# A change to a kernel

A Trainium2 kernel in raw Bass. Each change is traced through the code before it is run; then its result is given, and at the end why.

## The inputs

From the reference program:

~~~python
kernel_name = 'mk_flamingo_gated_d1_seqx_r4_7540d6'
~~~

The reference program's inputs, by name, type and shape:

~~~text
x: float32 [64, 128, 512]
ctx_512: float32 [64, 128, 128]
g_xattn: float32 [1]
g_ffn: float32 [1]
L0_ffn_Wr: float32 [512, 32]
L0_ffn_Wg: float32 [32, 512, 352]
L0_ffn_Wu: float32 [32, 512, 352]
L0_ffn_Wd: float32 [32, 352, 512]
L0_ffn_Wsg: float32 [512, 1408]
L0_ffn_Wsu: float32 [512, 1408]
L0_ffn_Wsd: float32 [1408, 512]
L0_ffn_Wse: float32 [512, 1]
~~~

## The kernel

This version passes the check below. Parts that the changes do not touch are left out, as marked.

~~~python
import concourse.bass as bass
from concourse import mybir
from contextlib import ExitStack
F32 = mybir.dt.float32
F32R = mybir.dt.float32r
U32 = mybir.dt.uint32
I32 = mybir.dt.int32
ALU = mybir.AluOpType
ACT = mybir.ActivationFunctionType
AX = mybir.AxisListType
NB, S, E = 64, 128, 512
NH, NKV, D = 32, 8, 16
G = NH // NKV
KC = E // 128
TOK = NB * S
NE, TOPK, CAP = 32, 4, 64
# ... lines 17 to 19 left out
NC = 4
# ... lines 21 to 23 left out
NPAIR = NE // 2
FEC = [(0, 128), (128, 128), (256, FE - 256)]
def wait(eng, sem, value):
    if not isinstance(value, int) or value > 0:
        eng.wait_ge(sem, value)
def alone(eng, sem):
    eng.sem_inc(sem, 1)
class Count:
    def __init__(self, sem):
        self.sem, self.at, self.base, self.turn = sem, 0, 0, 0
    def inc(self, ins, n=1):
        self.at += n
        ins.then_inc(self.sem, n)
    def value(self):
        return self.base + self.at + self.turn
    def wait(self, eng):
        eng.wait_ge(self.sem, self.value())
class Batch:
# ... lines 42 to 54 left out
    def par(self):
        return self.off % 2
    @property
    def ok(self):
        return not isinstance(self.pair, int) or 0 <= self.n < NB
def build(nc, x, ctx_in, g_xattn, g_ffn, Wr, Wg, Wu, Wd, Wsg, Wsu, Wsd, Wse, out):
    x_t = x
    out_rows = out.rearrange("b s e -> (b s) e")
    xn_dram = nc.dram_tensor("xn_rows", (TOK, E), F32, kind="Internal").ap()
    xT_dram = nc.dram_tensor("xn_cols", (KC, 128, TOK), F32, kind="Internal").ap()
    rw_dram = nc.dram_tensor("route_rows", (TOK, 2 * TOPK), F32, kind="Internal").ap()
    stack = ExitStack()
    with stack:
        def maker(scope):
            def sb(name, shape, dt=F32):
                return scope.enter_context(nc.sbuf_tensor(name, shape, dt))
            def ps(name, shape, dt=F32):
                return scope.enter_context(nc.psum_tensor(name, shape, dt))
            def sem(name):
                return scope.enter_context(nc.semaphore(name))
            return sb, ps, sem
        sb, _, sem = maker(stack)
        ident = sb("ident", [128, 128])
        tanh_x = sb("tanh_x", [128, 1])
        tanh_f = sb("tanh_f", [128, 1])
        slot_idx = sb("slot_idx", [128, NPAIR], U32)
        half_idx = sb("half_idx", [CAP, 2, NPAIR], U32)
        half_tok = sb("half_tok", [CAP, 2, NPAIR], U32)
        half_used = sb("half_used", [CAP, 2, NPAIR])
        gate_s = sb("gate_s", [128, NB])
        routing = stack.enter_context(ExitStack())
        sb, _, _ = maker(routing)
        top_val = sb("top_val", [128, NB * TOPK])
        top_idx = sb("top_idx", [128, NB * TOPK])
        gate_z = sb("gate_z", [128, NB])
        with ExitStack() as scope:
            sb, ps, sem = maker(scope)
            xs = [sb(f"xs{i}", [128, E]) for i in range(2)]
            xres = [sb(f"xres{i}", [128, E]) for i in range(2)]
            kv = [sb(f"kv{i}", [128, NKV * D]) for i in range(2)]
            vals = [sb(f"vals{i}", [128, NKV, 32]) for i in range(2)]
            ks = sb("ks", [128, NKV, 64])
            qraw = [sb(f"qraw{i}", [128, E]) for i in range(2)]
            qs = [sb(f"qs{i}", [128, NC, G, 2, 64]) for i in range(2)]
            qt = [sb(f"qt{i}", [128, NC, G * 128], F32R) for i in range(2)]
            kt = [sb(f"kt{i}", [128, NC, 2 * 128], F32R) for i in range(2)]
            probs = [sb(f"probs{i}", [128, 2 * 512]) for i in range(4)]
            ot_sb = [sb(f"ot_sb{i}", [128, 512]) for i in range(2)]
            o_sb = sb("o_sb", [128, E])
            rec = sb("rec", [128, 16])
            x2 = [sb(f"x2_{i}", [128, E]) for i in range(2)]
            xn = [sb(f"xn_{i}", [128, E]) for i in range(2)]
            xnT = [sb(f"xnT{i}", [128, KC, 128]) for i in range(2)]
            wr = sb("wr", [128, KC, NE + 1])
            negmax = [sb(f"negmax{i}", [128, 8]) for i in range(2)]
            mt = [sb(f"mt{i}", [8, 128], F32R) for i in range(2)]
            st1, st2 = sb("st1", [128, 6]), sb("st2", [128, 6])
            mv1 = [sb(f"mv1_{i}", [128, 2]) for i in range(2)]
            mv2 = [sb(f"mv2_{i}", [128, 2]) for i in range(2)]
            ve1, rs1 = sb("ve1", [128, 1]), sb("rs1", [128, 1])
            ve2, rs2 = sb("ve2", [128, 1]), sb("rs2", [128, 1])
            mhalf = sb("mhalf", [128, 1])
            lg = sb("lg", [128, NE + 1])
            v8 = sb("v8", [128, 8])
            i8 = sb("i8", [128, 8], U32)
            gx, gf = sb("gx", [128, 1]), sb("gf", [128, 1])
            p_max = ps("p_max", [128, 2, 512])
            p_exp = ps("p_exp", [128, 2, 512])
# ... lines 123 to 129 stand in the diff
            v_in = [sem(f"v_in{i}") for i in range(2)]
            mrow_in = [sem(f"mrow_in{i}") for i in range(2)]
            x2_out = [sem(f"x2_out{i}") for i in range(2)]
            xn_out = [sem(f"xn_out{i}") for i in range(2)]
            xnT_out = [sem(f"xnT_out{i}") for i in range(2)]
            wr_in, g_in = sem("wr_in"), sem("g_in")
            spare_d, spare_p, spare_s = sem("spare_d"), sem("spare_p"), sem("spare_s")
            consts, tanh_done = sem("consts"), sem("tanh_done")
            pads, id0 = sem("pads"), sem("id0")
            rs1_done, rs2_done, qraw_done = sem("rs1_done"), sem("rs2_done"), sem("qraw_done")
            top_done, kept = sem("top_done"), sem("kept")
            stat1, stat2 = sem("stat1"), sem("stat2")
            ks_done, qs_done, xn_done = sem("ks_done"), sem("qs_done"), sem("xn_done")
            pool_chain, dve_chain = sem("pool_chain"), sem("dve_chain")
            tq_mm, k_mm, p1_mm, p2_mm = sem("tq_mm"), sem("k_mm"), sem("p1_mm"), sem("p2_mm")
            pv_mm, ot_mm, mt_mm = sem("pv_mm"), sem("ot_mm"), sem("mt_mm")
            xnT_mm, lg_mm = sem("xnT_mm"), sem("lg_mm")
            max_done, exp_done, tq_done = sem("max_done"), sem("exp_done"), sem("tq_done")
            kt_done, pv_done, mt_done = sem("kt_done"), sem("pv_done"), sem("mt_done")
            ot_done, x2_done, xnT_done, lg_done = sem("ot_done"), sem("x2_done"), sem("xnT_done"), sem("lg_done")
            FIRST, LAST = 5, 61
            def iterations(eng, body, count=None):
                for b in range(FIRST):
                    body(Batch((b - 1) // 2, b - 2 * ((b - 1) // 2)))
                start = count.at if count else 0
                with eng.Fori((FIRST - 1) // 2, (LAST - 1) // 2) as pair:
                    if count:
                        count.turn = (pair - (FIRST - 1) // 2) * count.per_turn
                    body(Batch(pair, 1))
                    body(Batch(pair, 2))
                if count:
                    assert count.at - start == count.per_turn, count.at - start
                    count.turn = 0
                    count.at = start + count.per_turn * ((LAST - FIRST) // 2)
                for b in range(LAST, NB + 4):
                    body(Batch((b - 1) // 2, b - 2 * ((b - 1) // 2)))
            block = scope.enter_context(nc.Block())
            @block.sync
            def _(sp):
                sp.dma_start(wr[:, :, 0:NE], Wr.rearrange("(k p) e -> p k e", p=128)).then_inc(wr_in, 16)
                sp.dma_start(wr[:, :, NE:NE + 1], Wse.rearrange("(k p) e -> p k e", p=128),
                             allow_slow_non_contiguous=True).then_inc(wr_in, 16)
                sp.dma_start(gx[:, :], g_xattn.rearrange("(a n) -> a n", a=1).to_broadcast([128, 1])).then_inc(g_in, 16)
                sp.dma_start(gf[:, :], g_ffn.rearrange("(a n) -> a n", a=1).to_broadcast([128, 1])).then_inc(g_in, 16)
                def load_in(b):
                    wait(sp, qraw_done, b.n - 1)
                    sp.dma_start(xs[b.par][:, :], x_t[b.n]).then_inc(x_in[b.par], 16)
                    wait(sp, ks_done, b.n - 1)
                    sp.dma_start(kv[b.par][:, :], ctx_in[b.n]).then_inc(kv_in[b.par], 16)
                def body(B):
                    if isinstance(B.n, int) and B.n == 0:
                        load_in(B)
                        load_in(B + 1)
                        load_in(B + 2)
                    for c in range(NC):
                        m = (B - 1, 3) if c == 0 else (B, c - 1)
                        if m[0].ok:
                            b, cc = m
                            wait(sp, mt_done, 4 * b.n + cc + 1)
                            for g2 in range(2):
                                sp.dma_start(qt[b.par][64 * g2:64 * g2 + 1, cc, :].bitcast(F32),
                                             mt[cc % 2][4 * g2:4 * g2 + 4, :].bitcast(F32)).then_inc(mrow_in[cc % 2], 16)
                        if c == 0:
                            if (B - 1).ok:
                                wait(sp, x2_done, (B - 1).n - 1)
                                sp.dma_start(xres[(B - 1).par][:, :], x_t[(B - 1).n]).then_inc(xres_in[(B - 1).par], 16)
                            if (B - 3).ok:
                                b = B - 3
                                wait(sp, xn_done, b.n + 1)
                                sp.dma_start(xn_dram[bass.ts(b.n, 128), :], xn[b.par][:, :]).then_inc(xn_out[b.par], 16)
                        if c == 1:
                            if (B + 3).ok:
                                load_in(B + 3)
                            if B.ok:
# ... lines 204 to 206 left out
                                sp.dma_start(vals[B.par][:, :, 0:D], ctx_in[B.n].rearrange("t (g d) -> t g d", d=D)).then_inc(v_in[B.par], 16)
                            if (B - 3).ok:
                                b = B - 3
                                wait(sp, xnT_done, b.n + 1)
                                alone(sp, spare_s)
                                sp.dma_start(xT_dram[:, :, bass.ts(b.n, 128)].rearrange("k p t -> p k t"), xnT[b.par][:, :, :]).then_inc(xnT_out[b.par], 16)
                        if c == 2 and (B - 2).ok:
                            b = B - 2
                            wait(sp, x2_done, b.n + 1)
                            sp.dma_start(out_rows[bass.ts(b.n, 128), :], x2[b.par][:, :]).then_inc(x2_out[b.par], 16)
                iterations(sp, body)
                for s in (x2_out, xn_out, xnT_out):
                    for i in range(2):
                        sp.wait_ge(s[i], 16 * (NB // 2))
            @block.gpsimd
            def _(pool):
                nc.gpsimd.memset(ident[:, :], 0.0).then_inc(id0, 1)
                pool.wait_ge(id0, 1)
                nc.gpsimd.affine_select(out=ident[:, :], in_=ident[:, :], compare_op=ALU.not_equal, fill=1.0, base=0,
# ... lines 226 to 229 left out
                chain = Count(pool_chain)
                def inverse_root(b, stat, mv, ve, rs, used, done):
                    pool.wait_ge(stat, b.n + 1)
                    alone(pool, spare_p)
                    chain.inc(nc.gpsimd.tensor_scalar(ve[:, :], mv[b.par][:, 1:2], EPS, None, ALU.add))
                    chain.wait(pool)
                    wait(pool, used, b.n)
                    alone(pool, spare_p)
                    nc.gpsimd.tensor_tensor(rs[:, :], ve[:, :], mhalf[:, :], ALU.pow).then_inc(done, 1)
                def k_stacks(b):
                    pool.wait_ge(kv_in[b.par], 16 * (b.half + 1))
                    wait(pool, k_mm, b.n)
                    alone(pool, spare_p)
                    kin = kv[b.par][:, :].rearrange("p (g d) -> p g d", d=D)
                    nc.gpsimd.tensor_scalar(ks[:, :, 16:32].bitcast(F32R), kin, 1.0, 0.0, ALU.mult, ALU.add)
                    chain.inc(nc.gpsimd.tensor_scalar(ks[:, :, 48:64].bitcast(F32R), kin, 1.0, 0.0, ALU.mult, ALU.add))
                    chain.wait(pool)
                    nc.gpsimd.tensor_tensor(ks[:, :, 32:48], kin, ks[:, :, 16:32], ALU.subtract).then_inc(ks_done, 1)
                def q_stacks(b):
                    pool.wait_ge(qraw_done, b.n + 1)
                    wait(pool, tq_mm, 4 * (b.n - 1))
                    alone(pool, spare_p)
                    def stack(part, g2):
                        return qs[b.par][:, :, :, g2, 16 * part:16 * part + 16]
                    def heads(g2):
                        return qraw[b.par][:, :].rearrange("p (c g i d) -> p c g i d", g=2, i=G, d=D)[:, :, g2, :, :]
                    for part in (1, 2):
                        for g2 in range(2):
                            last = nc.gpsimd.tensor_scalar(stack(part, g2).bitcast(F32R), heads(g2), 1.0, 0.0, ALU.mult, ALU.add)
                    chain.inc(last)
                    chain.wait(pool)
                    for g2 in range(2):
                        last = nc.gpsimd.tensor_tensor(stack(3, g2), heads(g2), stack(1, g2), ALU.subtract)
                    last.then_inc(qs_done, 1)
                def body(B):
                    if isinstance(B.n, int) and B.n == 0:
                        inverse_root(B, stat1, mv1, ve1, rs1, qraw_done, rs1_done)
                        k_stacks(B)
                        q_stacks(B)
                        inverse_root(B + 1, stat1, mv1, ve1, rs1, qraw_done, rs1_done)
                    if (B + 1).ok:
                        k_stacks(B + 1)
                        q_stacks(B + 1)
                    if (B + 2).ok:
                        inverse_root(B + 2, stat1, mv1, ve1, rs1, qraw_done, rs1_done)
                    if (B - 2).ok:
                        inverse_root(B - 2, stat2, mv2, ve2, rs2, xn_done, rs2_done)
                    b = B - 4
                    if b.ok:
                        pool.wait_ge(top_done, b.n + 1)
                        alone(pool, spare_p)
                        nc.gpsimd.tensor_copy(top_val[:, bass.ts(b.n, TOPK)], v8[:, 0:TOPK])
                        nc.gpsimd.tensor_copy(gate_z[:, bass.ts(b.n, 1)], lg[:, NE:NE + 1])
                        nc.gpsimd.tensor_copy(top_idx[:, bass.ts(b.n, TOPK)], i8[:, 0:TOPK]).then_inc(kept, 1)
                chain.per_turn = 2 * (1 + 1 + 1 + 1)
                iterations(pool, body, chain)
            @block.scalar
            def _(act):
                act.wait_ge(g_in, 32)
                nc.scalar.activation(tanh_x[:, :], gx[:, :], ACT.Tanh).then_inc(tanh_done, 1)
                nc.scalar.activation(tanh_f[:, :], gf[:, :], ACT.Tanh).then_inc(tanh_done, 1)
                act.wait_ge(pads, 8)
# ... lines 292 to 299 stand in the diff
                    wait(act, p2_mm, 4 * (b.n - 2) + c + 1)
                    nc.scalar.activation(qt[b.par][:, c, :], p_tq[:, :], ACT.Copy).then_inc(tq_done, 1)
                def pv_evac(b, s):
                    act.wait_ge(pv_mm, 2 * b.n + s + 1)
                    wait(act, ot_mm, 2 * (b.n - 1) + s + 1)
                    nc.scalar.activation(ot_sb[s][:, :], p_pv[:, :], ACT.Copy).then_inc(pv_done, 1)
                def body(B):
                    if isinstance(B.n, int) and B.n == 0:
                        k_evac(B)
                        q_evac(B, 0)
                    for c in range(NC):
                        b = B - 1
                        if b.ok:
                            act.wait_ge(p2_mm, 4 * b.n + c + 1)
# ... lines 314 to 325 stand in the diff
                            pv_evac(B - 1, 0)
                        if c == 3 and (B + 1).ok:
                            k_evac(B + 1)
                        if c < 3 and B.ok:
                            q_evac(B, c + 1)
                        if c == 3 and (B + 1).ok:
                            q_evac(B + 1, 0)
                        b, cc = (B - 1, 3) if c == 0 else (B, c - 1)
# ... lines 334 to 340 stand in the diff
                for i in range(2):
                    nc.vector.memset(vals[i][:, :, 16:32], 0.0).then_inc(pads, 1)
                dve.wait_ge(pads, 2)
                for i in range(2):
                    nc.vector.memset(vals[i][:, :, 16:17], 1.0).then_inc(pads, 1)
                for i in range(2):
                    nc.vector.memset(qs[i][:, :, :, :, 0:16], 0.0).then_inc(pads, 1)
                nc.vector.memset(kt[0][:, :, :].bitcast(F32), 0.0)
                nc.vector.memset(kt[1][:, :, :].bitcast(F32), 0.0).then_inc(pads, 1)
                nc.vector.memset(ks[:, :, 0:16], 0.0).then_inc(dve_chain, 1)
                chain = Count(dve_chain)
                chain.at = 1
                chain.wait(dve)
                nc.vector.memset(ks[:, :, 0:1], 1.0).then_inc(pads, 1)
                dve.wait_ge(consts, 1)
                dve.wait_ge(tanh_done, 2)
                def stats(b, source, st, mv, done):
                    chain.inc(nc.vector.bn_stats(st[:, :], source))
                    chain.wait(dve)
                    alone(dve, spare_d)
                    nc.vector.bn_aggr(mv[b.par][:, :], st[:, :]).then_inc(done, 1)
                def stats_x(b):
                    dve.wait_ge(x_in[b.par], 16 * (b.half + 1))
                    stats(b, xs[b.par][:, :], st1, mv1, stat1)
                def layer_norm(b, source, mv, rs, ready, target, done):
                    dve.wait_ge(ready, b.n + 1)
                    nc.vector.tensor_scalar(target[b.par][:, :], source[b.par][:, :], mv[b.par][:, 0:1], rs[:, 0:1],
                                            ALU.subtract, ALU.mult).then_inc(done, 1)
                def norm_x(b):
                    wait(dve, qs_done, b.n - 1)
                    layer_norm(b, xs, mv1, rs1, rs1_done, qraw, qraw_done)
                def normalise(b, s):
                    dve.wait_ge(ot_mm, 2 * b.n + s + 1)
                    v = p_ot[:, :].rearrange("p (i q r) -> p i q r", i=G, q=4)
                    chain.inc(nc.vector.reciprocal(rec[:, :].rearrange("p (i q) -> p i q", i=G), v[:, :, :, D]))
                    chain.wait(dve)
                    if s == 0:
                        wait(dve, x2_done, b.n)
                    ov = o_sb[:, 256 * s:256 * s + 256].rearrange("p (q i d) -> p i q d", q=4, i=G)
                    rv = rec[:, :].rearrange("p (i q) -> p i q", i=G).unsqueeze(3).to_broadcast([128, G, 4, D])
                    nc.vector.tensor_tensor(ov, v[:, :, :, 0:D], rv, ALU.mult).then_inc(ot_done, 1)
                def body(B):
                    if isinstance(B.n, int) and B.n == 0:
                        stats_x(B)
# ... lines 385 to 395 stand in the diff
                            nc.vector.tensor_reduce(negmax[c % 2][:, :].rearrange("p (g i) -> p i g", i=G),
                                                    p_max[:, :, :].rearrange("p a (h g t) -> p (a h) g t", g=2, t=128),
                                                    AX.X, ALU.max, negate=True).then_inc(max_done, 1)
                        if c == 0:
                            if (B + 1).ok:
# ... lines 401 to 416 stand in the diff
                            dve.wait_ge(xres_in[b.par], 16 * (b.half + 1))
                            wait(dve, x2_out[b.par], 16 * b.half)
                            nc.vector.scalar_tensor_tensor(x2[b.par][:, :], o_sb[:, :], tanh_x[:, 0:1], xres[b.par][:, :],
# ... lines 420 to 432 stand in the diff
            def _(pe):
                pe.wait_ge(consts, 1)
                pe.wait_ge(wr_in, 32)
                pe.wait_ge(pads, 8)
# ... lines 437 to 445 stand in the diff
                    wait(pe, tq_done, 4 * b.n + c)
                    for i in range(G):
                        last = tr(p_tq[:, 128 * i:128 * i + 128], qs[b.par][:, c, i, :, :].rearrange("p g r -> p (g r)"), ident[:, :])
                    last.then_inc(tq_mm, 1)
                def pv(b, s):
                    pe.wait_ge(exp_done, 4 * b.n + 2 * s + 2)
# ... lines 452 to 457 stand in the diff
                                  probs[2 * s + q // 2][:, 512 * (q % 2):512 * (q % 2) + 512], start=True, stop=True)
                    last.then_inc(pv_mm, 1)
# ... lines 460 to 465 stand in the diff
                def body(B):
                    if isinstance(B.n, int) and B.n == 0:
                        k_cols(B)
                        q_cols(B, 0)
                    for c in range(NC):
                        b = B - 1
                        if b.ok:
                            pe.wait_ge(mrow_in[c % 2], 32 * (2 * b.n + c // 2 + 1))
                            wait(pe, exp_done, 4 * b.n + c)
                            for g2 in range(2):
# ... lines 476 to 507 stand in the diff
                        if c == 3 and (B + 1).ok:
                            q_cols(B + 1, 0)
                        if B.ok:
                            pe.wait_ge(tq_done, 4 * B.n + c + 1)
                            pe.wait_ge(kt_done, B.n + 1)
                            wait(pe, max_done, 4 * B.n + c)
                            for i in range(G):
                                last = mm(p_max[:, i // 2, 256 * (i % 2):256 * (i % 2) + 256], qt[B.par][:, c, 128 * i:128 * i + 128],
                                          kt[B.par][:, c, :], start=True, stop=True)
                            last.then_inc(p1_mm, 1)
                        b, cc = (B - 1, 3) if c == 0 else (B, c - 1)
# ... lines 519 to 529 stand in the diff
            sb, ps, sem = maker(scope)
            WORK = 2048
            chosen = sb("chosen", [128, NB, NE])
            eq = sb("eq", [128, NB, NE])
            iota_e = sb("iota_e", [128, NE])
            key_of = sb("key_of", [128, WORK])
            keys = sb("keys", [128, WORK])
            first = sb("first", [128, CAP])
            merge = sb("merge", [NE, 4 * CAP])
            firsts = sb("firsts", [NE, CAP])
            toks = sb("toks", [NE, CAP])
            halves = sb("halves", [CAP, 2, NPAIR])
            dv = sb("dv", [128, NB, TOPK])
            wsum, wrec = sb("wsum", [128, NB]), sb("wrec", [128, NB])
            route = sb("route", [128, NB, 2 * TOPK])
            zc, ez, ez1, sg = sb("zc", [128, NB]), sb("ez", [128, NB]), sb("ez1", [128, NB]), sb("sg", [128, NB])
            p_key = ps("p_key", [128, 4, 512])
            p_tok = ps("p_tok", [128, 512])
            chosen_done = sem("chosen_done")
            iota_done, key_mm, tok_mm, toks_done = sem("iota_done"), sem("key_mm"), sem("tok_mm"), sem("toks_done")
            dv_done, ew_done, route_done, route_out, seq = sem("dv_done"), sem("ew_done"), sem("route_done"), sem("route_out"), sem("r_seq")
            block = scope.enter_context(nc.Block())
            @block.gpsimd
            def _(pool):
                nc.gpsimd.iota(iota_e[:, :], pattern=[[1, NE]], base=0, channel_multiplier=0,
                               allow_small_or_imprecise_dtypes=True).then_inc(iota_done, 1)
                pool.wait_ge(iota_done, 1)
                for q in range(4):
                    nc.gpsimd.iota(key_of[32 * q:32 * q + 32, :], pattern=[[-4 * S, NB // 4], [-1, S]], base=TOK - S * q,
                                   channel_multiplier=0, allow_small_or_imprecise_dtypes=True).then_inc(iota_done, 1)
            @block.tensor
            def _(pe):
                pe.wait_ge(chosen_done, 1)
                for b in range(NB // 4):
                    last = nc.tensor.transpose(p_key[:, b // 4, 128 * (b % 4):128 * (b % 4) + 128],
                                               chosen[:, 4 * b:4 * b + 4, :].rearrange("p q e -> p (q e)"), ident[:, :])
                last.then_inc(key_mm, 1)
                pe.wait_ge(toks_done, 1)
                nc.tensor.transpose(p_tok[0:CAP, 0:NE], toks[:, :], ident[0:NE, 0:NE]).then_inc(tok_mm, 1)
            @block.scalar
            def _(act):
                act.wait_ge(dv_done, 1)
                nc.scalar.activation(route[:, :, TOPK:2 * TOPK], dv[:, :, :], ACT.Exp).then_inc(ew_done, 1)
                nc.scalar.activation(ez[:, :], zc[:, :], ACT.Exp, scale=-1.0).then_inc(ew_done, 1)
            @block.vector
            def _(dve):
                chain = Count(seq)
                def link(ins):
                    chain.inc(ins)
                    chain.wait(dve)
                dve.wait_ge(iota_done, 1)
                ti = top_idx[:, :].rearrange("p (b k) -> p b k", k=TOPK)
                for k in range(TOPK):
                    target = chosen if k == 0 else eq
                    link(nc.vector.tensor_tensor(target[:, :, :], iota_e[:, :].unsqueeze(1).to_broadcast([128, NB, NE]),
                                                 ti[:, :, k:k + 1].to_broadcast([128, NB, NE]), ALU.is_equal))
                    if k:
                        link(nc.vector.tensor_tensor(chosen[:, :, :], chosen[:, :, :], eq[:, :, :], ALU.add))
                dve.drain()
                dve.sem_inc(chosen_done, 1)
                nc.vector.tensor_scalar(zc[:, :], gate_z[:, :], -87.0, None, ALU.max)
                tv = top_val[:, :].rearrange("p (b k) -> p b k", k=TOPK)
                nc.vector.tensor_tensor(dv[:, :, :], tv, tv[:, :, 0:1].to_broadcast([128, NB, TOPK]), ALU.subtract).then_inc(dv_done, 1)
# ... lines 593 to 596 left out
                nc.vector.tensor_tensor(route[:, :, TOPK:2 * TOPK], route[:, :, TOPK:2 * TOPK],
                                        wrec[:, :].unsqueeze(2).to_broadcast([128, NB, TOPK]), ALU.mult).then_inc(route_done, 1)
# ... lines 599 to 608 left out
                for q in range(4):
                    chain.inc(nc.vector.tensor_copy(merge[:, CAP * q:CAP * q + CAP], first[32 * q:32 * q + 32, :]))
                chain.wait(dve)
# ... lines 612 to 617 left out
                pt = p_tok[0:CAP, 0:NE].rearrange("c (i h) -> c h i", h=2)
# ... lines 619 to 630 left out
        with ExitStack() as scope:
            sb, ps, sem = maker(scope)
            wgu_h = sb("wgu_h", [128, 2, KC, FS], F32R)
            wgu_l = sb("wgu_l", [128, 2, KC, FS], F32R)
            wd_h = sb("wd_h", [128, FC, E], F32R)
            wd_l = sb("wd_l", [128, FC, E], F32R)
            xraw = sb("xraw", [128, KC, TILE])
            xh = sb("xh", [128, KC, TILE], F32R)
            xl = sb("xl", [128, KC, TILE], F32R)
# ... lines 640 to 643 left out
            ew = sb("ew", [128, 2 * 2 * KC * FE])
            egu = ew[:, :].rearrange("p (h w k f) -> p h w k f", h=2, w=2, k=KC)
            edn = ew[:, 0:2 * 3 * E].rearrange("p (h c n) -> p h c n", h=2, c=3)
            xe = sb("xe", [128, E])
            xeT = sb("xeT", [128, KC, 128])
# ... lines 649 to 656 left out
            rwg = sb("rwg", [CAP, NE, 2 * TOPK])
            gidx = [sb(f"gidx{i}", [CAP, 1], U32) for i in range(4)]
            e_of = sb("e_of", [CAP, NE])
            weq = ehT[0:CAP, 0, :].rearrange("p (e k) -> p e k", k=TOPK)
            w_slot = sb("w_slot", [CAP, 2, NPAIR])
            acc = ps("acc", [128, TB, 512])
            p_g, p_u = ps("p_g", [128, 512]), ps("p_u", [128, 512])
            p_x, p_y = ps("p_x", [128, 512]), ps("p_y", [128, 512])
# ... lines 665 to 680 left out
            for w, src in enumerate((Wsg, Wsu)):
                for k in range(KC):
# ... lines 683 to 692 left out
            def _(sp):
# ... lines 694 to 708 left out
                def body(i, last):
                    if not last:
                        sp.wait_ge(xlo_done, KC * i + KC)
# ... lines 712 to 724 left out
                    alone(sp, spare_s2)
# ... lines 726 to 729 left out
            def _(pool):
                nc.gpsimd.memset(eo[:, :], 0.0).then_inc(eo_zero, 1)
                nc.gpsimd.iota(e_of[:, :], pattern=[[1, NE]], base=0, channel_multiplier=0,
                               allow_small_or_imprecise_dtypes=True).then_inc(eof_set, 1)
                for e in range(NE):
# ... lines 735 to 741 left out
                with pool.Fori(0, NT) as i:
                    pool.wait_ge(xeT_mm, i)
                    pool.wait_ge(eo_done, 2 * i)
                    alone(pool, spare_p2)
# ... lines 746 to 750 left out
                    alone(pool, spare_p2)
# ... lines 752 to 754 left out
                    alone(pool, spare_p2)
                    for h in range(2):
# ... lines 757 to 760 left out
                        alone(pool, spare_p2)
# ... lines 762 to 765 left out
                        alone(pool, spare_p2)
            @block.scalar
            def _(act):
                for j in range(NP):
                    act.wait_ge(wraw_in[j % 4], 16 * (j // 4 + 1))
                    nc.scalar.activation(pieces[j][2], staged(j), ACT.Copy).then_inc(whi_done, 1)
                def split_x(i):
                    act.wait_ge(xraw_in, 16 * (i + 1))
                    wait(act, u_mm, FC * i)
                    for k in range(KC):
                        nc.scalar.activation(xh[:, k, :], xraw[:, k, :], ACT.Copy).then_inc(xhi_done, 1)
                split_x(0)
                def body(i, last):
                    for f in range(FC):
# ... lines 780 to 782 left out
                        if f == 0:
                            act.wait_ge(xeT_mm, i + 1)
                            nc.scalar.activation(xeT[:, :, :].rearrange("p k t -> p (k t)"), p_x[:, :], ACT.Copy).then_inc(xeT_done, 1)
# ... lines 786 to 788 left out
                        if f == 3:
                            act.wait_ge(ehT_mm, i + 1)
                            nc.scalar.activation(ehT[:, 0:2, :], p_y[:, 0:256].rearrange("p (c t) -> p c t", c=2), ACT.Copy)
                            nc.scalar.activation(ehT[0:FE - 256, 2, :], p_y[0:FE - 256, 256:384], ACT.Copy).then_inc(ehT_done, 1)
# ... lines 793 to 798 left out
            def _(dve):
# ... lines 800 to 802 left out
                def split_x(i):
                    for k in range(KC):
                        dve.wait_ge(xhi_done, KC * i + k + 1)
                        nc.vector.tensor_tensor(xl[:, k, :], xraw[:, k, :], xh[:, k, :].bitcast(F32), ALU.subtract).then_inc(xlo_done, 1)
                split_x(0)
                for r in range(4):
                    dve.wait_ge(rw_in[r], 16 * (NE // 4))
                dve.wait_ge(eof_set, 1)
                chain = Count(wchain)
                def link(ins):
                    chain.inc(ins)
                    chain.wait(dve)
                link(nc.vector.tensor_tensor(weq[:, :, :], rwg[:, :, 0:TOPK], e_of[:, :].unsqueeze(2).to_broadcast([CAP, NE, TOPK]), ALU.is_equal))
# ... lines 816 to 857 left out
            def _(pe):
                mm, tr = nc.tensor.matmul, nc.tensor.transpose
                def down(i, f):
# ... lines 861 to 863 left out
                    for j in range(TB):
                        t = slice(128 * j, 128 * j + 128)
                        a, b = hr(hh, f), hr(hl, f)
                        mm(acc[:, j, :], a[:, t], wd_h[:, f, :], start=(f == 0), stop=False)
                        mm(acc[:, j, :], a[:, t], wd_l[:, f, :], start=False, stop=False)
                        last = mm(acc[:, j, :], b[:, t], wd_h[:, f, :], start=False, stop=(f == FC - 1))
                    last.then_inc(dn_mm, 1)
                pe.wait_ge(wlo_done, NP)
                def body(i):
                    for f in range(FC):
                        cols = slice(128 * f, 128 * f + 128)
                        for w, bank, done, free in ((0, p_g, g_mm, silu_done), (1, p_u, u_mm, h_done)):
                            wait(pe, free, FC * i + f)
                            for k in range(KC):
                                if f == 0 and w == 0:
                                    pe.wait_ge(xlo_done, KC * i + k + 1)
                                mm(bank[:, :], wgu_h[:, w, k, cols], xh[:, k, :], start=(k == 0), stop=False)
                                mm(bank[:, :], wgu_h[:, w, k, cols], xl[:, k, :], start=False, stop=False)
                                last = mm(bank[:, :], wgu_l[:, w, k, cols], xh[:, k, :], start=False, stop=(k == KC - 1))
                            last.then_inc(done, 1)
                        if f == 0:
                            pe.wait_ge(xe_in, 16 * (i + 1))
                            wait(pe, y_done, i)
                            for k in range(KC):
                                last = tr(p_x[:, 128 * k:128 * k + 128], xe[:, 128 * k:128 * k + 128], ident[:, :])
                            last.then_inc(xeT_mm, 1)
                        if f == 1:
                            pe.wait_ge(xeT_done, i + 1)
                            pe.wait_ge(egu_in, 64 * (i + 1))
                            for w, bank, done in ((0, p_y, eg_mm), (1, p_x, eu_mm)):
                                for k in range(KC):
                                    for h in range(2):
                                        last = mm(bank[CAP * h:CAP * h + CAP, 0:FE], xeT[:, k, CAP * h:CAP * h + CAP], egu[:, h, w, k, :],
                                                  start=(k == 0), stop=(k == KC - 1))
                                last.then_inc(done, 1)
                        if f == 3:
                            pe.wait_ge(eh_done, i + 1)
                            for c, (a, n) in enumerate(FEC):
                                last = tr(p_y[0:n, 128 * c:128 * c + 128], eh[:, a:a + n], ident[:, :])
                            last.then_inc(ehT_mm, 1)
                        if f == 5:
                            pe.wait_ge(ehT_done, i + 1)
                            pe.wait_ge(edn_in, 64 * (i + 1))
                            for c, (a, n) in enumerate(FEC):
                                for h in range(2):
                                    last = mm(p_x[CAP * h:CAP * h + CAP, :], ehT[0:n, c, CAP * h:CAP * h + CAP], edn[0:n, h, c, :],
# ... lines 910 to 920 left out
_OUTS = [((NB, S, E), 'float32')]
# ... lines 922 to 939 left out
~~~

## The check

Each version is built for the chip and then run in the instruction-level simulator with its race detector on. The run must end, and the outputs must be finite and agree with the reference within bounds. A version can fail by a data race, a semaphore race, a deadlock, NaN or inf, wrong values, a read of memory that it has not written, or a refusal by the build. The simulator fills memory that was never written with NaN and refuses most reads of bytes that still belong to an earlier tile.

## Change 1, to the kernel above

~~~diff
--- before.py
+++ after.py
@@ -123,7 +123,7 @@
             p_tq = ps("p_tq", [128, 512])
             p_pv = ps("p_pv", [128, 512])
             p_ot = ps("p_ot", [128, 512])
-            p_ms = ps("p_ms", [128, 512])
+            p_mt = ps("p_mt", [8, 128])
             x_in = [sem(f"x_in{i}") for i in range(2)]
             kv_in = [sem(f"kv_in{i}") for i in range(2)]
             xres_in = [sem(f"xres_in{i}") for i in range(2)]
@@ -292,8 +292,8 @@
                 def k_evac(b):
                     act.wait_ge(k_mm, b.n + 1)
                     wait(act, p2_mm, 4 * (b.n - 1))
-                    nc.scalar.activation(kt[b.par][0:64, :, 0:128], p_ms[0:64, :].rearrange("p (c t) -> p c t", c=NC), ACT.Copy)
-                    nc.scalar.activation(kt[b.par][64:128, :, 128:256], p_ms[64:128, :].rearrange("p (c t) -> p c t", c=NC),
+                    nc.scalar.activation(kt[b.par][0:64, :, 0:128], p_pv[0:64, :].rearrange("p (c t) -> p c t", c=NC), ACT.Copy)
+                    nc.scalar.activation(kt[b.par][64:128, :, 128:256], p_pv[64:128, :].rearrange("p (c t) -> p c t", c=NC),
                                          ACT.Copy).then_inc(kt_done, 1)
                 def q_evac(b, c):
                     act.wait_ge(tq_mm, 4 * b.n + c + 1)
@@ -314,12 +314,12 @@
                             wait(act, pv_mm, 2 * (b.n - 1) + c // 2 + 1)
                             nc.scalar.activation(probs[c][:, :], p_exp[:, :, :].rearrange("p a b -> p (a b)"), ACT.Exp,
                                                  scale=float(D) ** -0.5).then_inc(exp_done, 1)
-                        if c == 2 and (B - 3).ok:
+                        if c == 1 and (B - 3).ok:
                             b = B - 3
                             act.wait_ge(xnT_mm, b.n + 1)
                             wait(act, xnT_out[b.par], 16 * b.half)
                             wait(act, lg_mm, b.n - 1)
-                            nc.scalar.activation(xnT[b.par][:, :, :].rearrange("p k t -> p (k t)"), p_ot[:, :], ACT.Copy).then_inc(xnT_done, 1)
+                            nc.scalar.activation(xnT[b.par][:, :, :].rearrange("p k t -> p (k t)"), p_pv[:, :], ACT.Copy).then_inc(xnT_done, 1)
                         if c == 0 and (B - 2).ok:
                             pv_evac(B - 2, 1)
                         if c == 2 and (B - 1).ok:
@@ -334,7 +334,7 @@
                         if b.ok:
                             act.wait_ge(mt_mm, 4 * b.n + cc + 1)
                             wait(act, mrow_in[cc % 2], 32 * (2 * b.n + cc // 2))
-                            nc.scalar.activation(mt[cc % 2][:, :], p_ms[0:8, 0:128], ACT.Copy).then_inc(mt_done, 1)
+                            nc.scalar.activation(mt[cc % 2][:, :], p_mt[:, :], ACT.Copy).then_inc(mt_done, 1)
                 iterations(act, body)
             @block.vector
             def _(dve):
@@ -385,11 +385,15 @@
                         norm_x(B)
                         stats_x(B + 1)
                     for c in range(NC):
-                        if c == 1 and (B - 4).ok:
+                        if c == 2 and (B - 4).ok:
                             b = B - 4
                             dve.wait_ge(lg_mm, b.n + 1)
                             wait(dve, kept, b.n)
-                            nc.vector.tensor_copy(lg[:, :], p_ms[:, 0:NE + 1]).then_inc(lg_done, 1)
+                            nc.vector.tensor_copy(lg[:, :], p_ot[:, 0:NE + 1]).then_inc(lg_done, 1)
+                        if c == 1 and (B - 2).ok:
+                            normalise(B - 2, 1)
+                        if c == 3 and (B - 1).ok:
+                            normalise(B - 1, 0)
                         if B.ok:
                             dve.wait_ge(p1_mm, 4 * B.n + c + 1)
                             wait(dve, mt_mm, 4 * B.n + c - 1)
@@ -401,16 +405,6 @@
                                 norm_x(B + 1)
                             if (B + 2).ok:
                                 stats_x(B + 2)
-                        if c == 1 and (B - 2).ok:
-                            normalise(B - 2, 1)
-                        if c == 1 and (B - 4).ok:
-                            b = B - 4
-                            dve.wait_ge(lg_done, b.n + 1)
-                            alone(dve, spare_d)
-                            chain.inc(nc.vector.max(v8[:, :], lg[:, 0:NE]))
-                            chain.wait(dve)
-                            alone(dve, spare_d)
-                            nc.vector.max_index(i8[:, :], v8[:, :], lg[:, 0:NE]).then_inc(top_done, 1)
                         if c == 2 and (B - 2).ok:
                             b = B - 2
                             dve.wait_ge(ot_done, 2 * b.n + 2)
@@ -420,13 +414,19 @@
                                                            ALU.mult, ALU.add).then_inc(x2_done, 1)
                             dve.wait_ge(x2_done, b.n + 1)
                             stats(b, x2[b.par][:, :], st2, mv2, stat2)
-                        if c == 3 and (B - 1).ok:
-                            normalise(B - 1, 0)
                         if c == 3 and (B - 2).ok:
                             b = B - 2
                             wait(dve, xnT_mm, b.n - 1)
                             wait(dve, xn_out[b.par], 16 * b.half)
                             layer_norm(b, x2, mv2, rs2, rs2_done, xn, xn_done)
+                        if c == 3 and (B - 4).ok:
+                            b = B - 4
+                            dve.wait_ge(lg_done, b.n + 1)
+                            alone(dve, spare_d)
+                            chain.inc(nc.vector.max(v8[:, :], lg[:, 0:NE]))
+                            chain.wait(dve)
+                            alone(dve, spare_d)
+                            nc.vector.max_index(i8[:, :], v8[:, :], lg[:, 0:NE]).then_inc(top_done, 1)
                 chain.per_turn = 2 * (1 + 1 + 1 + 1 + 1)
                 iterations(dve, body, chain)
             @block.tensor
@@ -437,9 +437,9 @@
                 mm, tr = nc.tensor.matmul, nc.tensor.transpose
                 def k_cols(b):
                     pe.wait_ge(ks_done, b.n + 1)
-                    wait(pe, mt_done, 4 * b.n - 2)
+                    wait(pe, pv_done, 2 * b.n - 3)
                     for c in range(NC):
-                        last = tr(p_ms[:, 128 * c:128 * c + 128], ks[:, 2 * c:2 * c + 2, :].rearrange("p g r -> p (g r)"), ident[:, :])
+                        last = tr(p_pv[:, 128 * c:128 * c + 128], ks[:, 2 * c:2 * c + 2, :].rearrange("p g r -> p (g r)"), ident[:, :])
                     last.then_inc(k_mm, 1)
                 def q_cols(b, c):
                     pe.wait_ge(qs_done, b.n + 1)
@@ -452,6 +452,10 @@
                     if s == 0:
                         pe.wait_ge(v_in[b.par], 16 * (b.half + 1))
                     wait(pe, pv_done, 2 * b.n + s)
+                    if s == 1 and (b + 2).ok:
+                        pe.wait_ge(kt_done, b.n + 3)
+                    if s == 0 and (b - 2).ok:
+                        pe.wait_ge(xnT_done, b.n - 1)
                     for q in range(4):
                         g = 4 * s + q
                         last = mm(p_pv[32 * q:32 * q + 32, :], vals[b.par][:, g, :],
@@ -460,6 +464,8 @@
                 def o_cols(b, s):
                     pe.wait_ge(pv_done, 2 * b.n + s + 1)
                     wait(pe, ot_done, 2 * b.n + s)
+                    if s == 0 and (b - 3).ok:
+                        pe.wait_ge(lg_done, b.n - 2)
                     for i in range(G):
                         last = tr(p_ot[:, 128 * i:128 * i + 128], ot_sb[s][:, 128 * i:128 * i + 128], ident[:, :])
                     last.then_inc(ot_mm, 1)
@@ -476,32 +482,31 @@
                                 last = mm(p_exp[:, g2, :], kt[b.par][:, c, 128 * g2:128 * g2 + 128], qt[b.par][:, c, :],
                                           start=True, stop=True)
                             last.then_inc(p2_mm, 1)
-                        if c == 2 and (B - 3).ok:
+                        if c == 1 and (B - 3).ok:
                             b = B - 3
                             pe.wait_ge(xn_done, b.n + 1)
-                            pe.wait_ge(ot_done, 2 * b.n + (4 if (b + 1).ok else 2))
+                            pe.wait_ge(pv_done, 2 * b.n + (4 if (b + 1).ok else 2))
+                            wait(pe, xnT_done, b.n)
                             for k in range(KC):
-                                last = tr(p_ot[:, 128 * k:128 * k + 128], xn[b.par][:, 128 * k:128 * k + 128], ident[:, :])
+                                last = tr(p_pv[:, 128 * k:128 * k + 128], xn[b.par][:, 128 * k:128 * k + 128], ident[:, :])
                             last.then_inc(xnT_mm, 1)
                         if c == 3 and (B + 1).ok:
                             k_cols(B + 1)
-                        if c == 1 and (B - 4).ok:
+                        if c == 2 and (B - 1).ok:
+                            pv(B - 1, 0)
+                        if c == 2 and (B - 4).ok:
                             b = B - 4
                             pe.wait_ge(xnT_done, b.n + 1)
-                            pe.wait_ge(mt_done, 4 * B.n if (B - 1).ok else 4 * NB)
+                            pe.wait_ge(ot_done, 2 * b.n + 6 if (b + 2).ok else 2 * NB)
                             wait(pe, lg_done, b.n)
                             for k in range(KC):
-                                last = mm(p_ms[:, 0:NE + 1], xnT[b.par][:, k, :], wr[:, k, :], start=(k == 0), stop=(k == KC - 1))
+                                last = mm(p_ot[:, 0:NE + 1], xnT[b.par][:, k, :], wr[:, k, :], start=(k == 0), stop=(k == KC - 1))
                             last.then_inc(lg_mm, 1)
                         if c == 0 and (B - 2).ok:
                             pv(B - 2, 1)
-                        if c == 2 and (B - 1).ok:
-                            pv(B - 1, 0)
                         if c == 1 and (B - 2).ok:
                             o_cols(B - 2, 1)
                         if c == 3 and (B - 1).ok:
-                            if (B - 3).ok:
-                                pe.wait_ge(xnT_done, (B - 3).n + 1)
                             o_cols(B - 1, 0)
                         if c < 3 and B.ok:
                             q_cols(B, c + 1)
@@ -519,11 +524,7 @@
                         if b.ok:
                             pe.wait_ge(max_done, 4 * b.n + cc + 1)
                             wait(pe, mt_done, 4 * b.n + cc)
-                            if cc == 2 and (b + 1).ok:
-                                pe.wait_ge(kt_done, b.n + 2)
-                            if cc == 0:
-                                wait(pe, lg_done, b.n - 3)
-                            last = tr(p_ms[0:8, 0:128], negmax[cc % 2][:, :], ident[:, :])
+                            last = tr(p_mt[:, :], negmax[cc % 2][:, :], ident[:, :])
                             last.then_inc(mt_mm, 1)
                 iterations(pe, body)
         with ExitStack() as scope:
~~~

### Trace

1. Hunks in order.
   - PSUM: `p_ms [128,512]` becomes `p_mt [8,128]`.
   - ACT: `k_evac` reads `p_pv`; the xnT evacuation moves from c==2 to c==1 and reads `p_pv`; `mt` is copied from `p_mt`.
   - DVE: the `lg` copy moves to c==2 and reads `p_ot`; both `normalise` calls move ahead of the `negmax` reduce; the top-k block moves to the end of c==3.
   - PE: `k_cols` writes `p_pv` and waits `pv_done`; `pv` gains `kt_done` and `xnT_done` waits; `o_cols` gains `lg_done`; xnT transposes go to `p_pv` at c==1; `lg` matmuls go to `p_ot` at c==2; the `o_cols` wait on `xnT_done` and two waits before the `mt` transpose go.

2. Space and operands. Banks are 2+2+1+1+1 for `p_max`, `p_exp`, `p_tq`, `p_pv`, `p_ot`, then `p_mt` with 512 bytes per partition. The total is at most 8, and the five full tensors leave `p_mt` its own bank even unpadded. The transpose of `negmax` [128,8] gives [8,128], which fits `p_mt[:, :]`. Readers of PSUM are ACT and DVE only, which is legal.

3. Who uses `p_pv` in trip B? On PE: c0 `pv(B-2,1)`, c1 xnT(B-3), c2 `pv(B-1,0)`, c3 `k_cols(B+1)`. ACT reads it at the same four places in the same order. DVE no longer touches it and never did, so only PE writes against ACT reads need ordering.

4. Each `p_pv` handover, at B=10.
   - `pv(8,1)` follows `k_cols(10)`: `kt_done >= b.n + 3` = 11, the count after `k_evac(10)`.
   - xnT(7) follows `pv(8,1)`: `pv_done >= 2*7+4` = 18, the count after `pv_evac(8,1)`.
   - `pv(9,0)` follows xnT(7): `xnT_done >= 8`, which is xnT(7).
   - `k_cols(11)` follows `pv(9,0)`: `2*11-3` = 19 = 2·9+1.
   
   All four constants are exact.

5. First trips. `k_cols(1)` at B=0, c3 has wait value -1, so none. Can it overwrite `p_pv` before `k_evac(0)` has read it? At c0 the p1 block already ran `pe.wait_ge(kt_done, B.n + 1)` = 1 on PE, so no. `pv(0,0)` at B=1, c2 has no `xnT_done` wait and `pv_done` 0; its predecessor is `k_cols(1)`, and p1 at B=1, c0 waited `kt_done >= 2`. `pv(1,0)` at B=2 waits `pv_done >= 2`, covering `pv(0,1)`, which itself waited `kt_done >= 3`.

6. Last trips. At B=64, `pv(62,1)` skips `kt_done` since batch 64 does not exist; its predecessor is `pv(62,0)`, covered by `pv_done >= 125`. xnT(62) at B=65 waits 128, reached by `pv_evac(63,1)` in c0 of that trip. xnT(63) at B=66 takes the else arm, 128, plus `xnT_done >= 63`. Inside the hardware loop (B 5 to 60) every `.ok` is true, and B-4=1 and B+3=63 agree with that.

7. `p_ot`: PE does c1 `o_cols(B-2,1)`, c2 lg(B-4), c3 `o_cols(B-1,0)`; DVE reads in that order. At B=10:
   - lg(6) waits `ot_done >= 2*6+6` = 18 = after `normalise(8,1)`.
   - `o_cols(9,0)` waits `lg_done >= 7`, which is lg(6).
   - `o_cols(8,1)` waits `ot_done >= 17`, after `normalise(8,0)` of the previous trip.
   
   First lg at B=4: value 6, after `normalise(2,1)` in the same trip. Last: lg(62) and lg(63) wait 128. The argument `2 * b.n + 6 if (b + 2).ok else 2 * NB` parses as one conditional, so it holds.

8. Bits in the shared banks. The lg group opens with `start=(k == 0)` and runs its four matmuls with nothing between them in that bank. The Trainium skill's PSUM page says the first matmul of a group clears the bits of its bank and quadrants, not data, and overwrites; other users there are transposes or single `start=True` matmuls, already evacuated. No open group is cut.

9. Does the new order make a cycle? DVE at c1 now blocks in `normalise(B-2,1)` before its reduce. That needs PE `o_cols(B-2,1)`, preceded at c1 by p2(B-1,1) (needs exp of c0) and xnT(B-3). xnT(B-3) needs `xn_done >= B-2`, from layer_norm in trip B-1, c3, and `pv_done` from ACT c0. ACT c0 ends with mt(B-1,3), whose transpose needs `max_done` 4B, from DVE trip B-1. PE c0's p1 also needs only that. No link returns to DVE c1.

10. c2: DVE first waits `lg_mm`. PE reaches lg after p2(B-1,2) and `pv(B-1,0)`; the latter needs `xnT_done >= B-2`, ACT c1, which waits `lg_mm >= B-4` (the lg of trip B-1). PE's own c1 tail, p1(B,1) and mt(B,0), needs `max_done >= 4B+1`, the c0 reduce. lg needs `ot_done` from DVE c1. All lie earlier.

11. c3: `normalise(B-1,0)` needs `o_cols(B-1,0)`, behind `k_cols(B+1)`. That needs `ks_done` from pool trip B, which starts after pool has seen `top_done` of trip B-1. Top-k now ends trip B-1 after layer_norm, and pool issues `inverse_root(B-3, stat2...)` before waiting `top_done`, so layer_norm's `rs2_done` is not held back. The order is acyclic.

12. SBUF hazards of the moves. `normalise(B-1,0)` overwrites `o_sb[0:256]` at c3 behind `x2_done >= B-1`, set at c2. `rec` is rewritten only after `ot_mm`, whose transposes waited the earlier `ot_done`. `lg`, `v8` and `i8` are protected by `wait(dve, kept, b.n)` before the copy; top-k follows `lg_done`. `xnT[b.par]` at its earlier place still waits `xnT_out` and `lg_mm >= b-1`, which covers lg(b-2).

13. Removed waits. `kt_done` and `lg_done` before the `mt` transpose, and `mt_done` before lg and `k_cols`, guarded `p_ms` sharing only. `p_mt` has one writer, guarded by `mt_done >= 4b+cc`, and one reader, guarded by `mt_mm`. The p1 block keeps its own `kt_done`. The xnT reader of `p_ot` is gone, so its `ot_done` and the `o_cols` `xnT_done` waits have no object left.

14. DVE `chain`: five increments per batch still (two stats, two normalise, one max), matching `per_turn` 10, so the assertion holds.

15. Weighing. No handover stayed open and no cycle appeared. The riskiest new access is `k_cols(1)` and then `pv(0,0)` in the early trips, where the new waits vanish; p1's `pe.wait_ge(kt_done, B.n + 1)` closes both. The forecast is that the version runs to the end with correct values.

Verdict before the run: it passes the check (chance of passing: 90 in 100).

### Result

The version passed the check.

## Why change 1 passed

A near version failed with a data race:

~~~text
PsumBankConflict: PSUM bank conflict (core 0): PE WRITE(p_ms) and the earlier Activation READ(p_ms) both use PSUM bank 7, partitions 0-31, and nothing orders them: the earlier instruction is Activation instruction #8 and engine PE is only synchronized with Activation instructions through #7.
Prior Instruction I-883 : ACT Activation wait:S[mt_mm]>=1 out=[dt.float32r@mt0_set:[[128, 8], [1, 128]]] in=[dt.float32@p_ms_set:[[512, 8], [1, 128]], 0, 1, 0] func=ActivationFunctionType.Copy  update:S[mt_done]++1
[cut]
~~~

From that version to this one (the hunks that bear on the fault; 6 others are left out):

~~~diff
--- before.py
+++ after.py
@@ -124,6 +124,5 @@
             p_pv = ps("p_pv", [128, 512])
             p_ot = ps("p_ot", [128, 512])
-            p_ms = ps("p_ms", [128, 512])
-            p_lg = p_ms[:, 256:256 + NE + 1]
+            p_mt = ps("p_mt", [8, 128])
             x_in = [sem(f"x_in{i}") for i in range(2)]
             kv_in = [sem(f"kv_in{i}") for i in range(2)]
@@ -336,5 +335,5 @@
                             act.wait_ge(mt_mm, 4 * b.n + cc + 1)
                             wait(act, mrow_in[cc % 2], 32 * (2 * b.n + cc // 2))
-                            nc.scalar.activation(mt[cc % 2][:, :], p_ms[0:8, 128 * (cc % 2):128 * (cc % 2) + 128], ACT.Copy).then_inc(mt_done, 1)
+                            nc.scalar.activation(mt[cc % 2][:, :], p_mt[:, :], ACT.Copy).then_inc(mt_done, 1)
                 iterations(act, body)
             @block.vector
@@ -521,6 +524,6 @@
                         if b.ok:
                             pe.wait_ge(max_done, 4 * b.n + cc + 1)
-                            wait(pe, mt_done, 4 * b.n + cc - 1)
-                            last = tr(p_ms[0:8, 128 * (cc % 2):128 * (cc % 2) + 128], negmax[cc % 2][:, :], ident[:, :])
+                            wait(pe, mt_done, 4 * b.n + cc)
+                            last = tr(p_mt[:, :], negmax[cc % 2][:, :], ident[:, :])
                             last.then_inc(mt_mm, 1)
                 iterations(pe, body)
~~~

The easiest place to break is the bank shared by PE's `negmax` transposes and ACT's copies into `mt`. In this version `p_mt` holds one [8, 128] block. Before each transpose PE runs `wait(pe, mt_done, 4 * b.n + cc)`, so ACT's copy of the previous block has finished. For batch 0, cc=1 the value is 1.

The near version put alternate blocks in columns 0:128 and 128:256 of `p_ms` and waited for `4 * b.n + cc - 1`. For batch 0, cc=1 that is 0, and `wait` emits nothing. The columns are disjoint but the bank is the same. The message's I-883 waits `mt_mm` >= 1 and writes `mt0`, so it is the copy for batch 0, cc=0. Counting ACT's instructions (two Tanh, two in `k_evac`, three `q_evac`, then this copy) gives #8. PE knew only #7, through `tq_done` >= 3. The PE write is likely the cc=1 transpose.

The rule is that two engines touching one bank and quadrant must be ordered. The message states it, and the skill's PSUM page agrees: guard by bank and quadrant, not by address. In this version `p_pv` and `p_ot` are handed over with exact counts, and the `lg` matmuls no longer sit in the mt bank.

On a chip. No chip run of this version is shown, and a pass in the simulator leaves that open.

The trace in hindsight. The forecast was right. Step 13 decided it: `p_mt` has one writer, guarded by `mt_done >= 4b+cc`, which is the very line the near version weakened. Step 2 had already given `p_mt` its own bank.

Step 9 says "PE c0's p1 also needs only that". The block also waits `tq_done` for 4B+1 and `kt_done` for B+1. Both come from ACT's trip B-1, c3 (for B = 0, from the first-trip prologue), so no cycle follows.

Step 15 named the early `p_pv` trips as the riskiest access; they held. The pass settles in the simulator the ordering of the `p_pv` and `p_ot` handovers and the absence of a deadlock.

To carry over. When two engines alternate halves of one PSUM bank, check that the writer waits for the other engine's read of the previous half; disjoint columns do not separate them, and a wait one count too low lets them overlap.
